# A change to a kernel

A Trainium2 kernel in Tile for eight cores. Each change is traced through the code before it is run; then its result is given, and at the end why.

## The inputs

From the reference program:

~~~python
kernel_name = 'mk_conv_preact_d1_conv_nhwc16_r2_6c1e6b'
_drawn_inputs = setup_float32
def setup_float32(seed: int=0):
    np.random.seed(seed)
    _w = jnp.asarray
    def _rec_inputs():
        import jax
        import jax.numpy as jnp
        _gk = jax.random.key(0)
        x = -0.0002928 + 1 * jax.random.normal(jax.random.fold_in(_gk, 1), (8, 256, 32, 16), jnp.float32)
        return x
    x = _rec_inputs()
    def _L0_conv_setup():
        import jax, jax.numpy as jnp
        import numpy as np
        B, S, C_IN, M = (8, 256, 32, 16)
        C_OUT, N_HEADS = (32, 8)
        C_H = C_OUT * N_HEADS
        def _mv_linear(x, W, b):
            return jnp.einsum('oc,bscm->bsom', W, x) + b[None, None, :, None]
        key = jax.random.key(0)
        ks = jax.random.split(key, 9)
        scale = 0.02
        return {'x': jax.random.normal(ks[0], (B, S, C_IN, M), dtype=jnp.float32), 'Wq': jax.random.normal(ks[1], (C_H, C_IN), dtype=jnp.float32) * scale, 'bq': jnp.zeros((C_H,), dtype=jnp.float32), 'Wk': jax.random.normal(ks[2], (C_H, C_IN), dtype=jnp.float32) * scale, 'bk': jnp.zeros((C_H,), dtype=jnp.float32), 'Wv': jax.random.normal(ks[3], (C_H, C_IN), dtype=jnp.float32) * scale, 'bv': jnp.zeros((C_H,), dtype=jnp.float32), 'Wo': jax.random.normal(ks[4], (C_OUT, C_H), dtype=jnp.float32) * scale, 'bo': jnp.zeros((C_OUT,), dtype=jnp.float32)}
    _L0_conv_all = _L0_conv_setup()
    _L0_conv_in = {k: v for k, v in _L0_conv_all.items() if k in ('Wq', 'bq', 'Wk', 'bk', 'Wv', 'bv', 'Wo', 'bo')}
    del _L0_conv_all
    return {'x': x, 'L0_conv_Wq': _L0_conv_in['Wq'], 'L0_conv_bq': _L0_conv_in['bq'], 'L0_conv_Wk': _L0_conv_in['Wk'], 'L0_conv_bk': _L0_conv_in['bk'], 'L0_conv_Wv': _L0_conv_in['Wv'], 'L0_conv_bv': _L0_conv_in['bv'], 'L0_conv_Wo': _L0_conv_in['Wo'], 'L0_conv_bo': _L0_conv_in['bo']}
def setup_float32(seed=0):
    import zlib
    import numpy as np
    out = dict(_drawn_inputs(seed))
    spreads = {'L0_conv_bq': (0.0, 0.388),
     'L0_conv_bk': (0.0, 0.338),
     'L0_conv_bv': (0.0, 0.1),
     'L0_conv_bo': (0.0, 0.1)}
    factors = {'L0_conv_Wq': 8.0, 'L0_conv_Wk': 3.111}
    for name, (base, spread) in spreads.items():
        noise = np.random.default_rng([zlib.crc32(name.encode()), seed]).standard_normal(out[name].shape)
        drawn = base * np.exp(spread * noise) if base else spread * noise
        out[name] = jnp.asarray(drawn.astype(out[name].dtype))
    for name, factor in factors.items():
        out[name] = (out[name] * factor).astype(out[name].dtype)
    return out
def setup_inputs():
    return {k: jnp.asarray(v).astype(jnp.bfloat16) for k, v in setup_float32(0).items()}
~~~

## The kernel

This version passes the check below.

~~~python
from contextlib import ExitStack
import concourse.bass as bass
import concourse.tile as tile
from concourse import mybir
from concourse.libnrt import PhysicalAddress
from concourse.masks import make_identity
from concourse.replica_groups import get_dma_mask_from_physical, logical_to_physical_core_id
BF = mybir.dt.bfloat16
F32 = mybir.dt.float32
I32 = mybir.dt.int32
ALU = mybir.AluOpType
ACT = mybir.ActivationFunctionType
AX = mybir.AxisListType
ENG = mybir.EngineType
EPS = 1e-5
def input_shard_spec():
    return {"x": (None, None, None, ("core_a", "core_b", "hbm"))}
class CopyOnAct:
    def __init__(self, nc):
        self.tensor_copy = nc.scalar.copy
def kernel(tc, ins, outs):
    nc = tc.nc
    x, out = ins["x"], outs[0]
    Wq, Wk, Wv, Wo = (ins["L0_conv_W" + k] for k in "qkvo")
    bq, bk, bv, bo = (ins["L0_conv_b" + k] for k in "qkvo")
    NB = 8
    groups = [(0, 2), (2, 4), (4, 5), (5, 6), (6, 7), (7, 8)]
    group_of = {b: gi for gi, (lo, hi) in enumerate(groups) for b in range(lo, hi)}
    with (
        tc.sbuf_pool(name="const", bufs=1) as cp,
        tc.sbuf_pool(name="work", bufs=2) as wp,
        tc.psum_pool(name="pqk", bufs=4) as pqk,
        tc.psum_pool(name="pg", bufs=1) as ppg,
        tc.psum_pool(name="pt", bufs=1) as ppt,
        tc.psum_pool(name="pc", bufs=2) as ppc,
        tc.manual_schedule(engines={ENG.PE, ENG.Activation, ENG.DVE, ENG.Pool, ENG.SP}),
        ExitStack() as stack,
    ):
        x_sb = cp.tile([128, NB, 2, 64], BF, name="x_sb")
        xv = x.rearrange("b (p s) c m -> p b (s c m)", p=128)
        x_dst = x_sb[:].rearrange("p b s f -> p b (s f)")
        wq_in = cp.tile([128, 2, 32], BF, name="wq_in")
        wk_in = cp.tile([128, 2, 32], BF, name="wk_in")
        wv_in = cp.tile([128, 2, 32], BF, name="wv_in")
        wo_in = cp.tile([32, 256], BF, name="wo_in")
        bq_in = cp.tile([128, 2], BF, name="bq_in")
        bk_in = cp.tile([128, 2], BF, name="bk_in")
        bv_in = cp.tile([128, 2], BF, name="bv_in")
        bo4 = cp.tile([1, 4, 32], BF, name="bo4")
        warm = cp.tile([1, 2], F32, name="warm")
        wview = lambda w: w.rearrange("(p h) c -> p h c", h=2)
        bview = lambda v: v.rearrange("(p h) -> p h", h=2)
        nc.vector.memset(warm[:], 0.0)
        nc.sync.dma_start(out=x_dst[:, 0:2], in_=xv[:, 0:2])
        nc.scalar.activation(out=warm[:, 1:2], in_=warm[:, 0:1], func=ACT.Exp)
        nc.sync.dma_start(out=wk_in[:], in_=wview(Wk))
        nc.scalar.dma_start(out=bk_in[:], in_=bview(bk))
        nc.sync.dma_start(out=wq_in[:], in_=wview(Wq))
        nc.scalar.dma_start(out=bq_in[:], in_=bview(bq))
        nc.sync.dma_start(out=x_dst[:, 2:4], in_=xv[:, 2:4])
        nc.sync.dma_start(out=x_dst[:, 4:8], in_=xv[:, 4:8])
        nc.sync.dma_start(out=wv_in[:], in_=wview(Wv))
        nc.sync.dma_start(out=wo_in[:], in_=Wo[:, :])
        nc.sync.dma_start(out=bv_in[:], in_=bview(bv))
        nc.sync.dma_start(out=bo4[:], in_=bo[None, None, :].to_broadcast([1, 4, 32]))
        par = cp.tile([66, 66], I32, name="par")
        nc.gpsimd.iota(par[:], pattern=[[1, 66]], base=0, channel_multiplier=1)
        ident = cp.tile([128, 128], BF, name="ident")
        make_identity(nc, ident[:])
        avg = cp.tile([128, 128], F32, name="avg")
        nc.vector.memset(avg[:], 1.0 / 16384.0)
        xc = cp.tile([128, NB, 2, 66], BF, name="xc")
        nc.vector.memset(xc[:, :, :, 64:66], 1.0)
        par2 = cp.tile([66, 66], I32, name="par2")
        nc.vector.tensor_scalar(par2[:], par[:], 1, None, op0=ALU.bitwise_and)
        sel = cp.tile([1, 66], BF, name="sel")
        nc.vector.memset(sel[:], 0.0)
        mask = cp.tile([66, 66], F32, name="mask")
        nc.vector.tensor_scalar(mask[:], par2[:], -1.0, 1.0, op0=ALU.mult, op1=ALU.add)
        nc.vector.memset(sel[:, 64:66], 1.0)
        mhalf = cp.tile([128, NB], F32, name="mhalf")
        nc.vector.memset(mhalf[:], -0.5)
        av = cp.tile([66, 2], F32, name="av")
        nc.vector.memset(av[64:66], 1.0)
        junk = cp.tile([128, NB, 128], BF, name="junk")
        st = cp.tile([128, 2, NB], F32, name="st")
        rstd = cp.tile([128, NB], F32, name="rstd")
        v0 = cp.tile([128, 2], F32, name="v0")
        def squares(b):
            nc.scalar.activation(
                out=junk[:, b], in_=x_sb[:, b].rearrange("p s f -> p (s f)"), func=ACT.Square,
                accum_out=st[:, 1, b : b + 1],
            )
        def row_sums(lo, hi):
            nc.vector.tensor_reduce(
                out=st[:, 0, lo:hi], in_=x_sb[:, lo:hi].rearrange("p b s f -> p b (s f)"), axis=AX.X, op=ALU.add
            )
        def stats_pe(lo, hi):
            ps = ppc.tile([128, 2, hi - lo], F32, name="pc")
            nc.tensor.matmul(ps[:], avg[:], st[:, :, lo:hi], start=True, stop=True)
            return ps
        def dup(w_in, b_in, w2):
            for h in range(2):
                nc.gpsimd.tensor_copy(
                    out=w2[:, h, 0:64].rearrange("p (c m) -> p c m", m=2),
                    in_=w_in[:, h].unsqueeze(2).to_broadcast([128, 32, 2]),
                )
            nc.gpsimd.tensor_copy(out=w2[:, :, 64:66], in_=b_in[:].unsqueeze(2).to_broadcast([128, 2, 2]))
        wk2 = cp.tile([128, 2, 66], BF, name="wk2")
        wq2 = cp.tile([128, 2, 66], BF, name="wq2")
        def weight_T(w2):
            ps = pqk.tile([66, 256], BF, name="qk")
            for h in range(2):
                nc.tensor.transpose(ps[:, h * 128 : (h + 1) * 128], w2[:, h, :], ident[:])
            return ps[:]
        wkT = cp.tile([66, 256], BF, name="wkT")
        wqT = cp.tile([66, 2, 256], BF, name="wqT")
        wv2 = cp.tile([128, 2, 66], BF, name="wv2")
        woT = cp.tile([128, 2, 32], BF, name="woT")
        t_sbs, xcTs, pgs = {}, {}, {}
        def centre(b, M):
            nc.vector.tensor_scalar(xc[:, b, :, 0:64], x_sb[:, b], M, None, op0=ALU.subtract)
        def normalize(b, eng):
            eng.tensor_scalar(
                xc[:, b, :, 0:64], x_sb[:, b], ms[:, 0, b : b + 1], rstd[:, b : b + 1],
                op0=ALU.subtract, op1=ALU.mult,
            )
        def gram1(pg, i, b):
            for s in range(2):
                a = xc[:, b, s, :]
                nc.tensor.matmul(pg[:, i], a, a, start=(s == 0), stop=(s == 1))
        def gram(b0):
            pg = ppg.tile([66, 2, 66], F32, name="pg")
            for i in range(2):
                gram1(pg, i, b0 + i)
            pgs[b0] = pg
        def gm_stage(b0):
            gm = wp.tile([66, 2, 66], BF, name="gm")
            nc.vector.tensor_tensor(
                out=gm[:], in0=pgs[b0][:], in1=mask[:].unsqueeze(1).to_broadcast([66, 2, 66]), op=ALU.mult
            )
            pt = ppt.tile([66, 2, 256], F32, name="pt")
            for i in range(2):
                nc.tensor.matmul(pt[:, i], gm[:, i], wkT[:], start=True, stop=True)
            return pt
        def t_evac(b0, pt):
            t_sb = wp.tile([66, 2, 256], BF, name="t_sb", bufs=3)
            nc.scalar.copy(out=t_sb[:], in_=pt[:])
            for i in range(2):
                t_sbs[b0 + i] = t_sb[:, i]
        def xcT_pe(b0):
            ptx = ppg.tile([66, 2, 2, 128], BF, name="pg")
            for i in range(2):
                for s in range(2):
                    nc.tensor.transpose(ptx[:, i, s], xc[:, b0 + i, s, :], ident[:])
            xcT = wp.tile([66, 2, 2, 128], BF, name="xcT", bufs=4)
            for i in range(2):
                xcTs[b0 + i] = xcT[:, i]
            return xcT, ptx
        def xcT_evac(b0, i, xp):
            nc.vector.tensor_copy(out=xp[0][:, i], in_=xp[1][:, i])
        ms = cp.tile([128, 2, NB], F32, name="ms")
        sq = cp.tile([128, NB], F32, name="sq")
        vv = cp.tile([128, NB], F32, name="vv")
        def var_a(ps, lo, hi):
            nc.vector.tensor_copy(out=ms[:, :, lo:hi], in_=ps[:])
        def var_b(lo, hi):
            nc.vector.tensor_tensor(out=sq[:, lo:hi], in0=ms[:, 0, lo:hi], in1=ms[:, 0, lo:hi], op=ALU.mult)
        def var_c(lo, hi):
            nc.vector.tensor_tensor(out=vv[:, lo:hi], in0=ms[:, 1, lo:hi], in1=sq[:, lo:hi], op=ALU.subtract)
        def var_d(lo, hi):
            nc.vector.tensor_scalar(vv[:, lo:hi], vv[:, lo:hi], 0.0, EPS, op0=ALU.max, op1=ALU.add)
        def rstd_of(lo, hi):
            nc.gpsimd.tensor_tensor(out=rstd[:, lo:hi], in0=vv[:, lo:hi], in1=mhalf[:, lo:hi], op=ALU.pow)
        qks, nms, es, rss = {}, {}, {}, {}
        def qk_stage(u, split=False):
            b, m = divmod(u, 2)
            if split:
                halves = [pqk.tile([128, 1, 256], F32, name="qk") for _ in range(2)]
                qks[u] = [(halves[0], 1), (halves[1], 1)]
                dst = [t[:, 0] for t in halves]
            else:
                qk = pqk.tile([128, 2, 256], F32, name="qk")
                qks[u] = [(qk, 2)]
                dst = [qk[:, h] for h in range(2)]
            for h in range(2):
                nc.tensor.matmul(
                    dst[h], wqT[:, m, h * 128 : (h + 1) * 128], t_sbs[b], start=True, stop=True
                )
            qks[u] += [dst]
        def max_stage(u):
            nms[u] = []
            for qk, w in qks[u][:-1]:
                nm = wp.tile([128, w], F32, name=f"nm{w}", bufs=4)
                nc.vector.tensor_reduce(out=nm[:], in_=qk[:], axis=AX.X, op=ALU.max, negate=True)
                nms[u] += [nm[:, i : i + 1] for i in range(w)]
        def exp_stage(u):
            b, m = divmod(u, 2)
            if m == 0:
                es[b] = wp.tile([128, 4, 256], BF, name="e", bufs=3)
                rss[b] = wp.tile([128, 4], F32, name="rs", bufs=3)
            for h in range(2):
                j = 2 * m + h
                nc.scalar.activation(
                    out=es[b][:, j], in_=qks[u][-1][h], func=ACT.Exp, bias=nms[u][h],
                    accum_out=rss[b][:, j : j + 1],
                )
        y_all = [
            cp.tile([128, 8, (hi - lo) * 128], BF, name=f"y_all{gi}") for gi, (lo, hi) in enumerate(groups)
        ]
        pcs, woss, wbs, ys = {}, {}, {}, {}
        def cs_of(gi):
            n = groups[gi][1] - groups[gi][0]
            return pcs[gi][:, 0 : 4 * n].rearrange("p (b m k) -> p b m k", b=n, m=2)
        def colsum_stage(b):
            gi = group_of[b]
            lo, hi = groups[gi]
            if b == lo:
                pcs[gi] = ppc.tile([128, 512], F32, name="pc")
            r = wp.tile([128, 4], BF, name="r")
            with nc.allow_low_precision("softmax weights feed a bf16 matmul"):
                nc.vector.reciprocal(out=r[:], in_=rss[b][:])
            cs = cs_of(gi)
            for m in range(2):
                for k in range(2):
                    for h in range(2):
                        j = 2 * m + h
                        nc.tensor.matmul(
                            cs[:, b - lo, m, k : k + 1], es[b][:, j, k * 128 : (k + 1) * 128], r[:, j : j + 1],
                            start=(h == 0), stop=(h == 1),
                        )
        def wos_stage(gi):
            n = groups[gi][1] - groups[gi][0]
            wos = wp.tile([128, 2 * n, 2, 32], BF, name="wos")
            eng, cs = nc.vector, pcs[gi][:, 0 : 4 * n]
            if gi == 0:
                eng, cs_sb = nc.gpsimd, wp.tile([128, 4 * n], F32, name="cs_sb")
                nc.vector.tensor_copy(out=cs_sb[:], in_=cs)
                cs = cs_sb[:]
            eng.tensor_tensor(
                out=wos[:],
                in0=woT[:].unsqueeze(1).to_broadcast([128, 2 * n, 2, 32]),
                in1=cs.rearrange("p (a k) -> p a k", k=2).unsqueeze(3).to_broadcast([128, 2 * n, 2, 32]),
                op=ALU.mult,
            )
            woss[gi] = wos
        def wf_stage(gi):
            n, wos = groups[gi][1] - groups[gi][0], woss[gi]
            wf = pcs[gi][0:66, 16 : 16 + 64 * n].rearrange("p (a o) -> p a o", o=32)
            for k in range(2):
                nc.tensor.matmul(wf, wv2[:, k, :], wos[:, :, k, :], start=(k == 0), stop=False)
            nc.tensor.matmul(
                wf, sel[:], bo4[:, 0 : 2 * n], start=False, stop=True
            )
        def wb_stage(gi):
            lo, hi = groups[gi]
            n = hi - lo
            wb = wp.tile([66, n, 32, 2], BF, name="wb")
            wf = pcs[gi][0:66, 16 : 16 + 64 * n].rearrange("p (b m o) -> p b m o", b=n, m=2)
            wbv = wb[:].rearrange("p b o m -> p b m o")
            own = mask[:, 64:66]
            if gi == 0:
                for i in range(2):
                    nc.vector.scalar_tensor_tensor(
                        out=wbv[:, i], in0=wf[:, i], scalar=av[:, i : i + 1],
                        in1=own.unsqueeze(2).to_broadcast([66, 2, 32]), op0=ALU.mult, op1=ALU.mult,
                    )
            else:
                nc.vector.tensor_tensor(
                    out=wbv, in0=wf, in1=own.unsqueeze(1).unsqueeze(3).to_broadcast([66, n, 2, 32]), op=ALU.mult
                )
            fin = pcs[gi][:, 144 : 144 + 128 * n].rearrange("p (b s f) -> p b s f", b=n, s=2)
            for i in range(n):
                for s in range(2):
                    nc.tensor.matmul(
                        fin[:, i, s], xcTs[lo + i][:, s], wb[:, i].rearrange("p o m -> p (o m)"),
                        start=True, stop=True,
                    )
        def y_stage(gi):
            lo, hi = groups[gi]
            n = hi - lo
            fin = pcs[gi][:, 144 : 144 + 128 * n].rearrange("p (b s f) -> p b s f", b=n, s=2)
            nc.vector.tensor_tensor(
                out=y_all[gi][:, 0].rearrange("p (b s f) -> p b s f", b=n, s=2), in0=fin, in1=x_sb[:, lo:hi],
                op=ALU.add,
            )
        def send(gi):
            for arm in tc.SwitchCoreId([ENG.Pool], n=512):
                r = arm.logical % 8
                dst = logical_to_physical_core_id(arm.logical - r, arm.node_id_4, trn_type="TRN2")
                if r == 0:
                    if gi == 0:
                        cc.wait_entry_barrier(synchronizes=[t[:] for t in y_all])
                    others = [
                        logical_to_physical_core_id(arm.logical + k, arm.node_id_4, trn_type="TRN2")
                        for k in range(1, 8)
                    ]
                    inc = sum(get_dma_mask_from_physical(p, dst).bit_count() for p in others)
                    cc.wait_inc(cc.sems[gi], inc, acquire=[y_all[gi][:]])
                else:
                    to = PhysicalAddress.from_phys(dst)
                    cc.remote_dma(
                        y_all[gi][:, r], y_all[gi][:, 0], remote_sem=cc.sems[gi], pid=to.pnc,
                        routing_id=to.rid, dma_engine_mask=get_dma_mask_from_physical(arm.pa.phys, dst),
                    )
        yos = {}
        def interleave(gi, qs, eng_of):
            lo, hi = groups[gi]
            n = 2 * (hi - lo)
            if gi not in yos:
                yos[gi] = cp.tile([128, n, 32, 8, 2], BF, name=f"yo{gi}")
            yo = yos[gi]
            src = y_all[gi][:].bitcast(F32).rearrange("p r (q c) -> p q c r", q=n)
            dst = yo[:].rearrange("p q c r m -> p q (c r m)").bitcast(F32).rearrange(
                "p q (c r) -> p q c r", r=8
            )
            for q in qs:
                eng_of(q).tensor_copy(out=dst[:, q], in_=src[:, q])
        def store(gi):
            lo, hi = groups[gi]
            for arm in tc.SwitchCoreId([ENG.SP], n=512):
                if arm.logical % 8 == 0:
                    nc.sync.dma_start(
                        out=out[lo:hi].rearrange("b (p s) c m -> p b (s c m)", p=128),
                        in_=yos[gi][:].rearrange("p (b s) c r m -> p b (s c r m)", s=2),
                    )
        for t in y_all[:2]:
            nc.gpsimd.memset(t[:].bitcast(F32), 0.0)
        row_sums(0, 2)
        squares(0)
        squares(1)
        dup(wk_in, bk_in, wk2)
        dup(wq_in, bq_in, wq2)
        ms0 = stats_pe(0, 2)
        ps = weight_T(wk2)
        psq = weight_T(wq2)
        squares(2)
        squares(3)
        nc.scalar.copy(out=wkT[:], in_=ps)
        msq = cp.tile([128, 2], F32, name="msq")
        for b in range(2):
            nc.vector.tensor_scalar(
                msq[:, b : b + 1], ms0[:, 0, b : b + 1], ms0[:, 0, b : b + 1], EPS,
                op0=ALU.mult, op1=ALU.subtract,
            )
        for b in range(2):
            nc.vector.tensor_scalar(
                v0[:, b : b + 1], ms0[:, 1, b : b + 1], msq[:, b : b + 1], EPS,
                op0=ALU.subtract, op1=ALU.max,
            )
            nc.gpsimd.tensor_tensor(
                out=av[0:64, b : b + 1], in0=v0[0:64, b : b + 1], in1=mhalf[0:64, b : b + 1], op=ALU.pow
            )
        pg = ppg.tile([66, 2, 66], F32, name="pg")
        for b in range(2):
            centre(b, ms0[:, 0, b : b + 1])
            gram1(pg, b, b)
        row_sums(2, 4)
        for m in range(2):
            nc.scalar.activation(out=wqT[:, m], in_=psq, func=ACT.Copy, scale=mask[:, m : m + 1])
        ms23 = stats_pe(2, 4)
        gm = wp.tile([66, 2, 66], BF, name="gm")
        pts = [ppt.tile([66, 256], F32, name="pt"), ppc.tile([66, 256], F32, name="pc")]
        t0 = [wp.tile([66, 256], BF, name=f"t0_{b}") for b in range(2)]
        for b in range(2):
            nc.vector.scalar_tensor_tensor(
                out=gm[:, b], in0=pg[:, b], scalar=av[:, b : b + 1], in1=mask[:], op0=ALU.mult, op1=ALU.mult
            )
            nc.tensor.matmul(pts[b][:], gm[:, b], wkT[:], start=True, stop=True)
            t_sbs[b] = t0[b][:]
        for t in y_all[2:]:
            nc.gpsimd.memset(t[:].bitcast(F32), 0.0)
        var_a(ms23, 2, 4)
        var_b(2, 4)
        squares(4)
        squares(5)
        var_c(2, 4)
        nc.vector.tensor_scalar(t0[0][:], pts[0][:], av[:, 0:1], None, op0=ALU.mult)
        nc.scalar.activation(out=t0[1][:], in_=pts[1][:], func=ACT.Copy, scale=av[:, 1:2])
        squares(6)
        squares(7)
        qk_stage(0, split=True)
        qk_stage(1)
        var_d(2, 4)
        rstd_of(2, 4)
        row_sums(4, 8)
        max_stage(0)
        exp_stage(0)
        ms47 = stats_pe(4, 8)
        for b in range(2, 4):
            normalize(b, nc.vector)
        gram(2)
        qk_stage(2)
        qk_stage(3)
        max_stage(1)
        exp_stage(1)
        var_a(ms47, 4, 8)
        ptn = gm_stage(2)
        var_b(4, 8)
        max_stage(2)
        var_c(4, 8)
        t_evac(2, ptn)
        qk_stage(4)
        var_d(4, 8)
        rstd_of(4, 8)
        max_stage(3)
        cc = stack.enter_context(
            tc.collective(
                replica_groups=[list(range(8))], shared_outs=[t[:] for t in y_all], sems=len(groups)
            )
        )
        for b in range(6, 8):
            normalize(b, nc.gpsimd)
        dup(wv_in, bv_in, wv2)
        ps = ppc.tile([128, 2, 32], BF, name="pc")
        wo_v = wo_in[:].rearrange("o (p h) -> o h p", h=2)
        for h in range(2):
            nc.tensor.transpose(ps[:, h], wo_v[:, h], ident[0:32, 0:32])
        def done(b, *stages):
            gi = group_of.get(b)
            if gi is not None and groups[gi][1] == b + 1:
                for f in stages:
                    f(gi)
        pool = lambda q: nc.gpsimd
        act = lambda q: CopyOnAct(nc)
        for u in range(2, 16):
            exp_stage(u)
            g, t = divmod(u, 4)
            b0 = 2 * g
            if u + 3 < 16:
                qk_stage(u + 3)
            if t == 0 and g < 3:
                t_evac(b0 + 2, ptn)
            if u == 3:
                colsum_stage(0)
            if t == (3, 3, 2, 0)[g] and g < 2:
                ptn = gm_stage(b0 + 4)
            if u + 2 < 16:
                max_stage(u + 2)
            if t == 0:
                colsum_stage(b0 - 1)
                for i in range(2):
                    xcT_evac(b0 - 2 if g == 1 else b0, i, xp)
                if g == 1:
                    xp = xcT_pe(2)
                if g == 2:
                    done(1, y_stage, send)
                done(b0 - 2, wb_stage)
            if t == 1:
                if g == 1:
                    for i in range(2):
                        xcT_evac(2, i, xp)
                    gram(6)
                done(b0 - 1, wos_stage)
                if g > 1:
                    done(b0 - 1, wf_stage)
                done(b0 - 2, y_stage, send)
            if t == 2:
                if g == 0:
                    for b in range(4, 6):
                        normalize(b, nc.vector)
                    gram(4)
                else:
                    colsum_stage(b0)
                    if g == 1:
                        done(1, wf_stage)
                    else:
                        done(b0 - 1, wb_stage)
            if t == 3:
                if g == 0:
                    nc.vector.tensor_copy(out=woT[:], in_=ps[:])
                    xp = xcT_pe(0)
                elif g < 3:
                    xp = xcT_pe(b0 + 2)
                if g == 1:
                    done(1, wb_stage)
                if g > 1:
                    done(b0 - 1, y_stage, send)
                    done(b0, wos_stage, wf_stage)
            if u == 9:
                interleave(0, range(4), pool)
                store(0)
            if u == 13:
                interleave(1, range(4), pool)
                store(1)
        done(6, wb_stage)
        colsum_stage(7)
        done(7, wos_stage, wf_stage)
        done(6, y_stage, send)
        done(7, wb_stage, y_stage, send)
        for gi in range(2, 5):
            interleave(gi, range(2), act)
            store(gi)
        interleave(5, range(2), lambda q: nc.vector)
        store(5)
~~~

## The check

Each version is built for the chip and then run in the instruction-level simulator with its race detector on. The run must end, and the outputs must be finite and agree with the reference within bounds. A version can fail by a data race, a semaphore race, a deadlock, NaN or inf, wrong values, a read of memory that it has not written, or a refusal by the build. The simulator fills memory that was never written with NaN and refuses most reads of bytes that still belong to an earlier tile. Tile gives a tile its slot at its first write; tiles of one tag take their slots in the order in which the code first writes them, while other ready work may be reordered; a deadlock over slots is found when the kernel is built.

## Change 1, to the kernel above

~~~diff
--- before.py
+++ after.py
@@ -78,6 +78,8 @@
         mask = cp.tile([66, 66], F32, name="mask")
         nc.vector.tensor_scalar(mask[:], par2[:], -1.0, 1.0, op0=ALU.mult, op1=ALU.add)
         nc.vector.memset(sel[:, 64:66], 1.0)
+        ones4 = cp.tile([128, 4], F32, name="ones4")
+        nc.vector.memset(ones4[:], 1.0)
         mhalf = cp.tile([128, NB], F32, name="mhalf")
         nc.vector.memset(mhalf[:], -0.5)
         av = cp.tile([66, 2], F32, name="av")
@@ -219,7 +221,10 @@
                 pcs[gi] = ppc.tile([128, 512], F32, name="pc")
             r = wp.tile([128, 4], BF, name="r")
             with nc.allow_low_precision("softmax weights feed a bf16 matmul"):
-                nc.vector.reciprocal(out=r[:], in_=rss[b][:])
+                if b < 4:
+                    nc.gpsimd.tensor_tensor(out=r[:], in0=ones4[:], in1=rss[b][:], op=ALU.divide)
+                else:
+                    nc.vector.reciprocal(out=r[:], in_=rss[b][:])
             cs = cs_of(gi)
             for m in range(2):
                 for k in range(2):
@@ -233,7 +238,7 @@
             n = groups[gi][1] - groups[gi][0]
             wos = wp.tile([128, 2 * n, 2, 32], BF, name="wos")
             eng, cs = nc.vector, pcs[gi][:, 0 : 4 * n]
-            if gi == 0:
+            if gi < 2:
                 eng, cs_sb = nc.gpsimd, wp.tile([128, 4 * n], F32, name="cs_sb")
                 nc.vector.tensor_copy(out=cs_sb[:], in_=cs)
                 cs = cs_sb[:]
@@ -397,18 +402,21 @@
         var_a(ms47, 4, 8)
         ptn = gm_stage(2)
         var_b(4, 8)
+        var_c(4, 8)
+        var_d(4, 8)
+        rstd_of(4, 8)
         max_stage(2)
-        var_c(4, 8)
         t_evac(2, ptn)
         qk_stage(4)
-        var_d(4, 8)
-        rstd_of(4, 8)
         max_stage(3)
         cc = stack.enter_context(
             tc.collective(
                 replica_groups=[list(range(8))], shared_outs=[t[:] for t in y_all], sems=len(groups)
             )
         )
+        for b in range(4, 6):
+            normalize(b, nc.vector)
+        gram(4)
         for b in range(6, 8):
             normalize(b, nc.gpsimd)
         dup(wv_in, bv_in, wv2)
@@ -427,14 +435,15 @@
             exp_stage(u)
             g, t = divmod(u, 4)
             b0 = 2 * g
+            if t == 0 and g < 3:
+                t_evac(b0 + 2, ptn)
+            if u == 6:
+                ptn = gm_stage(6)
             if u + 3 < 16:
                 qk_stage(u + 3)
-            if t == 0 and g < 3:
-                t_evac(b0 + 2, ptn)
             if u == 3:
+                ptn = gm_stage(4)
                 colsum_stage(0)
-            if t == (3, 3, 2, 0)[g] and g < 2:
-                ptn = gm_stage(b0 + 4)
             if u + 2 < 16:
                 max_stage(u + 2)
             if t == 0:
@@ -452,19 +461,15 @@
                         xcT_evac(2, i, xp)
                     gram(6)
                 done(b0 - 1, wos_stage)
-                if g > 1:
+                if g == 3:
                     done(b0 - 1, wf_stage)
                 done(b0 - 2, y_stage, send)
             if t == 2:
-                if g == 0:
-                    for b in range(4, 6):
-                        normalize(b, nc.vector)
-                    gram(4)
-                else:
+                if g:
                     colsum_stage(b0)
-                    if g == 1:
-                        done(1, wf_stage)
-                    else:
+                    if g < 3:
+                        done(b0 - 1, wf_stage)
+                    if g > 1:
                         done(b0 - 1, wb_stage)
             if t == 3:
                 if g == 0:
~~~

### Trace

1. The hunks, in order.
- `ones4`, an fp32 [128,4] constant in `const`, is set by a DVE memset.
- `colsum_stage`: for b < 4, `r` (tag `r`, two slots) comes from a Pool divide of `ones4` by `rss[b]`.
- `wos_stage`: groups 0 and 1 now go through `cs_sb` and Pool.
- Before the loop: `var_c(4, 8)`, `var_d(4, 8)` and `rstd_of(4, 8)` move ahead of `max_stage(2)`. `normalize` of 4 and 5 and `gram(4)` (tag `pg`, one slot) move out of the loop.
- Loop top: `t_evac` moves before `qk_stage(u + 3)`; `gm_stage(6)` runs at u=6 and `gm_stage(4)` at u=3 (tag `pt`, one slot).
- t==1 and t==2: `wf_stage` of group 1 moves from u=9 to u=10, and the t==2 branches are regrouped.

2. Operands of the divide. `out=r[:], in0=ones4[:], in1=rss[b][:]` are all [128,4] in SBUF: bf16 out, fp32 in. The Trainium skill's PSUM page denies GpSimd any PSUM access; `rs` is a `wp` tile, so that rule is kept. The bf16 output lies inside `allow_low_precision`. `ones4` is filled by its memset before any divide, a DVE-to-Pool dependency that Tile sees through the tile. Pool already executes `ALU.pow` in the same instruction form. The Trainium skill does not say whether Pool's ALU includes divide, so a small residue stays open.

3. Does `rss[b]` hold all four sums at each divide? Columns j = 2m+h are written by exps 2b and 2b+1. At u=3, `exp_stage(3)` has been issued and `colsum_stage(0)` needs exps 0 and 1. At u=4, b=1 needs 2 and 3. At u=6, b=2 needs 4 and 5. At u=8, b=3 needs 6 and 7. All precede in code, and ACT to Pool is a tracked edge.

4. Slots of `rs` and `e`, three each. Tile 3 first appears at u=6 and needs batch 0's readers from u=3. Tile 4 at u=8 needs batch 1's from u=4. Tile 6 at u=12 needs batch 3's divide from u=8. On Pool that divide precedes `send(0)`, because `colsum_stage(b0 - 1)` stands above `done(1, y_stage, send)`. The divide therefore does not sit behind the remote wait. Tag `r` has two slots: b=2's write waits for the PE reads of b=0, issued at u=3.

5. The single `pg` slot. First writes run: initial pg, `gram(2)`, `gram(4)` before the loop, `xcT_pe(0)` at u=3, `xcT_pe(2)` at u=4, `gram(6)` at u=5, `xcT_pe(4)` at u=7, `xcT_pe(6)` at u=11. Is each earlier holder read before its successor in code?
- `gm_stage(2)` precedes `gram(4)`.
- `gm_stage(4)` stands at u=3 above the t==3 block with `xcT_pe(0)`.
- At u=4, `xcT_evac(0, i, xp)` precedes `xcT_pe(2)`; at u=5, the evacuation of 2 precedes `gram(6)`.
- `gm_stage(6)` at u=6 precedes `xcT_pe(4)` at u=7; the evacuation of 4 at u=8 precedes `xcT_pe(6)`.

Every release stands ahead of the claim that needs it.

6. The single `pt` slot and the variable `ptn`. `t_evac(2, ptn)` runs before the loop; u=3 sets `ptn` for 4; u=4 evacuates `t_evac(4, ptn)` with b0=2; u=6 sets it for 6; u=8 evacuates 6. No value is overwritten before its evacuation. Readers: `qk_stage(8)` (b=4) at u=5 follows u=4, and `qk_stage(12)` (b=6) at u=9 follows u=8. `t_sb` has three slots for three tiles.

7. Can the moved `normalize` or `gram(4)` close a cycle? DVE runs var_c, var_d, `max_stage(2)`, `max_stage(3)`, then normalizes 4 and 5. The normalizes need Pool's `rstd_of(4, 8)`, which needs only var_d. The maxima need `qk_stage(2)` and `(3)`, issued earlier on PE. `gram(4)` follows `qk_stage(4)`, whose tag `qk` slot is freed by `exp_stage(0)`. PE's next `qk_stage(5)` needs `exp_stage(1)`, already queued. Every edge points backwards in code. `ms[:, 0, 4:6]` and `rstd[:, 4:6]` are written before their readers.

8. Do the regrouped branches run every stage once, in order? Group 0: wos u=5, wf u=6, wb u=7, y u=8. Group 1: wos u=9 (b0-1=3), wf then wb at u=10, y u=11. Group 2: wos and wf u=11, wb u=12, y u=13. Group 3: wos and wf at u=13 through `g == 3`, wb u=14, y u=15. Group 4: wos and wf u=15, the rest after the loop. At u=6, `done(1, wf_stage)` fires and g > 1 is false, so wb(0) is not doubled. At u=14, g < 3 is false, so wf(3) is not repeated.

9. Tag `pc`, two slots. `pcs[2]` at u=10 needs `y_stage(0)` from u=8. `pcs[3]` at u=12 takes group 1's slot and needs `y_stage(1)` from u=11. In group 1's bank, the colsum pairs end at u=8, before wf's `start=(k == 0)` at u=10. The zero region cleared by that start holds cs values that only the DVE copy reads; the Trainium skill's PSUM page says bits are cleared, not data, so cs also survives.

10. Pool's wait on core 0. `wos_stage(1)` at u=9 queues behind `cc.wait_inc(cc.sems[0], ...)` from u=8, and PE's wf(1) at u=10 then waits for Pool. Could this go round? Cores 1 to 7 take the other arm: their `remote_dma` sends `y_all[0][:, 0]` after their own `y_stage(0)`, which needs nothing computed on core 0. Their later Pool work meets no `wait_inc`. Core 0 stalls, then resumes. Semaphores stay one per group with the same increments.

11. New Pool operands in wos(1). `cs_sb` is [128, 8] for n=2, as for group 0, two slots for two tiles, filled by a DVE copy from PSUM. `woT` is written at u=3, before u=9. The third `wos` tile at u=11 needs wf(0) from u=6. The multiply reads and writes the same partitions.

12. Weighing: no fault appears on any schedule. The riskiest new access is Pool's group-1 multiply behind core 0's remote wait, closed by the sending arm `cc.remote_dma(...)` needing nothing that core 0 does behind that wait. Next is the one-slot `pg`, closed by `gm_stage(4)` standing above `xcT_pe(0)`. The remaining doubt is the legality of the Pool divide. The forecast is that the version passes.

Verdict before the run: it passes the check (chance of passing: 86 in 100).

### Result

The version was refused by the build.

~~~text
AssertionError: tensor_tensor on nc.gpsimd: divide with in0 dt.float32, in1 dt.float32 and out dt.bfloat16 has no Pool-engine datapath: with a floating-point out the Pool engine runs only pow, or add, subtract and mult on floating-point inputs (neuron-cc: NCC_IBIR766 "the Pool engine only supports pow/add/subtract/mult for float TensorTensor", or NCC_IXCG966 / NCC_IXCG083 when in0 is a 32- or 64-bit integer); use nc.vector.tensor_tensor
~~~

## Trying a fix

The message refuses a `tensor_tensor` on `nc.gpsimd`: divide with float32 `in0` and `in1` and a bfloat16 `out`. The only such call is the change's new line in `colsum_stage`, with fp32 `ones4` and `rss[b]` and the BF tile `r`. It is reached first at u=3, for b=0, and again for b=1 to 3. Step 2 left the legality of this operation open. With a floating-point output, the message allows Pool only pow, or add, subtract and mult on floating-point inputs. The repair has to supply 1/`rss[b]` with one of those. The sums raised to the power -1.0 give it, as `rstd_of` raises to -0.5. Moving the line to `nc.vector`, as the message suggests, would undo the change's offload, so the exponent constant and the operation are changed instead. No other printed line divides.

~~~diff
--- before.py
+++ after.py
@@ -79,6 +79,6 @@
         nc.vector.tensor_scalar(mask[:], par2[:], -1.0, 1.0, op0=ALU.mult, op1=ALU.add)
         nc.vector.memset(sel[:, 64:66], 1.0)
-        ones4 = cp.tile([128, 4], F32, name="ones4")
-        nc.vector.memset(ones4[:], 1.0)
+        mone4 = cp.tile([128, 4], F32, name="mone4")
+        nc.vector.memset(mone4[:], -1.0)
         mhalf = cp.tile([128, NB], F32, name="mhalf")
         nc.vector.memset(mhalf[:], -0.5)
@@ -223,5 +223,5 @@
             with nc.allow_low_precision("softmax weights feed a bf16 matmul"):
                 if b < 4:
-                    nc.gpsimd.tensor_tensor(out=r[:], in0=ones4[:], in1=rss[b][:], op=ALU.divide)
+                    nc.gpsimd.tensor_tensor(out=r[:], in0=rss[b][:], in1=mone4[:], op=ALU.pow)
                 else:
                     nc.vector.reciprocal(out=r[:], in_=rss[b][:])
~~~

Pow on Pool is among the operations the message allows, and the kernel already runs it on fp32 SBUF inputs. The sums of exponentials are positive, so the power -1.0 is finite and equals the reciprocal before rounding to bf16. The constant keeps its 16 bytes per partition, and no slot or order moves. The new risk is pow with a bf16 output, a form not run before, beside any fault in the reordered stages that the refusal hid. Both look small. Chance of passing: 88 in 100.

The patched version passed the check.

The run confirms that fp32 pow with a bf16 output builds on Pool, and that the reordered stages pass; the patched version was not run on a chip. The patch cures the fault for the check: the reciprocal is still computed on Pool for all four batches, by a permitted operation. It adds no order and gives up no part of the change. No other printed place needs mending.

## Why change 1 failed

The deciding rule comes from the build's message: which operation a float `tensor_tensor` on Pool may use is a question of its own, apart from shapes, memory space and the `allow_low_precision` block. Before the change, `nc.vector.reciprocal` formed every `r`, and the only `tensor_tensor` operations printed for Pool were pow and mult, so the rule was never met.

On a chip. The build refuses this version, so no program exists and nothing reaches a chip.

The trace in hindsight. Step 2 went wrong. It reached the deciding line, checked memory, shapes and precision, then wrote that "Pool already executes `ALU.pow` in the same instruction form". That shows the form is accepted for pow, not for divide. It left the question as "a small residue", and step 12 forecast a pass over it.

The printed kernel held a hint: its elementwise float arithmetic on Pool uses only `ALU.pow`, `ALU.mult` and `ALU.subtract`, and its one reciprocal is `nc.vector.reciprocal`. The Trainium skill's VectorE page describes divide operations in VectorE's own slices, which gives no licence for Pool. The message gives the exact list of operations.

Step 10 is false in its mechanism. By default `cc.wait_inc` executes nothing and holds no engine; core 0's later accesses to `y_all[0]` wait for the count. So `wos_stage(1)` does not queue behind it. Step 12 repeats the mistake if by "core 0's remote wait" it means `cc.wait_inc`. The conclusion that no cycle arises there is unaffected, and the patched version, which keeps that order, passed.

To carry over. When a change moves a float `tensor_tensor` to Pool, check the ALU operation itself against Pool's list of pow, add, subtract and mult; another operation already running there in the same form does not license it.
